# A change to a kernel

A Trainium2 kernel in raw Bass. Each change is traced through the code before it is run; then its result is given, and at the end why.

## The inputs

The reference program's inputs, by name, type and shape:

~~~text
x: float32 [4, 512, 320]
ctx_768: float32 [4, 512, 192]
L0_xattn_g1: float32 [320]
L0_xattn_be1: float32 [320]
L0_xattn_wq1: float32 [320, 1280]
L0_xattn_wk1: float32 [320, 1280]
L0_xattn_wv1: float32 [320, 1280]
L0_xattn_wo1: float32 [1280, 320]
L0_xattn_bo1: float32 [320]
L0_xattn_g2: float32 [320]
L0_xattn_be2: float32 [320]
L0_xattn_wq2: float32 [320, 1280]
L0_xattn_wk2: float32 [192, 1280]
L0_xattn_wv2: float32 [192, 1280]
L0_xattn_wo2: float32 [1280, 320]
L0_xattn_bo2: float32 [320]
L0_xattn_g3: float32 [320]
L0_xattn_be3: float32 [320]
L0_xattn_w_ff1: float32 [320, 2560]
L0_xattn_b_ff1: float32 [2560]
L0_xattn_w_ff2: float32 [1280, 320]
L0_xattn_b_ff2: float32 [320]
L1_xattn_n1_g: float32 [320]
L1_xattn_n1_b: float32 [320]
L1_xattn_q1: float32 [320, 320]
L1_xattn_k1: float32 [320, 320]
L1_xattn_v1: float32 [320, 320]
L1_xattn_o1_w: float32 [320, 320]
L1_xattn_o1_b: float32 [320]
L1_xattn_n2_g: float32 [320]
L1_xattn_n2_b: float32 [320]
L1_xattn_q2: float32 [320, 320]
L1_xattn_k2: float32 [192, 320]
L1_xattn_v2: float32 [192, 320]
L1_xattn_o2_w: float32 [320, 320]
L1_xattn_o2_b: float32 [320]
L1_xattn_n3_g: float32 [320]
L1_xattn_n3_b: float32 [320]
L1_xattn_ff_w1: float32 [320, 2560]
L1_xattn_ff_b1: float32 [2560]
L1_xattn_ff_w2: float32 [1280, 320]
L1_xattn_ff_b2: float32 [320]
L2_xattn_w_q: float32 [320, 320]
L2_xattn_w_k: float32 [320, 192]
L2_xattn_w_v: float32 [320, 192]
L2_xattn_w_k_dis: float32 [320, 192]
L2_xattn_w_v_dis: float32 [320, 192]
L2_xattn_w_gate: float32 [1, 192]
L2_xattn_b_gate: float32 [1]
L2_xattn_anat_gate_logit: float32 []
L2_xattn_dis_gate_logit: float32 []
L2_xattn_w_out: float32 [320, 320]
L2_xattn_b_out: float32 [320]
L3_xattn_Wq: float32 [320, 320]
L3_xattn_Wk: float32 [192, 320]
L3_xattn_Wv: float32 [192, 320]
L3_xattn_Wo: float32 [320, 320]
L3_xattn_bo: float32 [320]
~~~

## The kernel

This version passes the check below. Parts that the changes do not touch are left out, as marked.

~~~python
from contextlib import ExitStack
import concourse.bass as bass
from concourse import mybir
F32 = mybir.dt.float32
BF16 = mybir.dt.bfloat16
ALU = mybir.AluOpType
ACT = mybir.ActivationFunctionType
AX = mybir.AxisListType
P = 128
B = 4
N = 512
TB = N // P
D = 320
CD = 192
HEADS = 20
DFF = 1280
EPS = 1e-5
CH = [(0, 128), (128, 128), (256, 64)]
CCH = [(0, 128), (128, 64)]
UNITS = HEADS * TB
X_IN = 16
NTOK = 16
Q_PARTS = "hmhlhm"
K_PARTS = "hhmhlm"
def after(n, per, k):
    return n * per + max(k, 0)
class Memory:
    def __init__(self, nc, ctx):
        def sb(name, shape, dt=F32):
            return ctx.enter_context(nc.sbuf_tensor(name, shape, dt))
# ... lines 31 to 34 left out
        self.mixed = sb("mixed", [P, 10 * N])
# ... lines 36 to 44 left out
        self.negm = sb("negm", [P, 3, TB, 4])
        self.rec = sb("rec", [P, N])
        self.ox = sb("ox", [P, N])
        self.stats = sb("stats", [P, TB, 6])
        self.mv = sb("mv", [P, TB, 2])
# ... lines 50 to 58 left out
        self.pair = [ctx.enter_context(nc.psum_tensor(f"bank{i}", [P, 2, 512], F32)) for i in range(3)]
        self.bank = [self.pair[i // 2][:, i % 2, :] for i in range(6)]
        self.bank += [ctx.enter_context(nc.psum_tensor(f"bank{i}", [P, 512], F32)) for i in (6, 7)]
# ... lines 62 to 66 left out
        self.OB = self.bank[6]
        self.TR = self.bank[7]
class Stage:
    def __init__(self, nc, ctx, name, index, like=None, **kw):
        self.name, self.index, self.nc, self.ctx = name, index, nc, ctx
        self.sems = like.sems if like else {}
        self.first = like.first + B if like else 0
        self.kind = kw.pop("kind")
        self.prm = kw
        self.tag = name
        self.w_in = ctx.enter_context(nc.semaphore(f"{name}_w_in"))
    def sem(self, what):
        if what not in self.sems:
            self.sems[what] = self.ctx.enter_context(self.nc.semaphore(f"{self.name}_{what}"))
        return self.sems[what]
def program(nc, io):
    with ExitStack() as ctx:
        M = Memory(nc, ctx)
        stats, mv, vare, rstd, xn, xcopy = (ctx.enter_context(nc.semaphore(n)) for n in ("stats", "mv", "vare", "rstd", "xn", "xcopy"))
        x_done = ctx.enter_context(nc.semaphore("x_done"))
        consts = ctx.enter_context(nc.semaphore("consts"))
        consts0 = ctx.enter_context(nc.semaphore("consts0"))
        x_out = ctx.enter_context(nc.semaphore("x_out"))
        def att(name, i, big, ln, cross, **kw):
            return Stage(nc, ctx, name, i, kind="att", big=big, ln=ln, cross=cross, dh=64 if big else 16, group=2 if big else 4, **kw)
        ff0 = Stage(nc, ctx, "s2", 2, kind="ff", ln=True, cross=False, gelu=ACT.Gelu_apprx_tanh, **io["L0f"])
        wide = att("s0", 0, True, True, False, **io["L0a"])
# ... lines 94 to 105 left out
        NX = B * TB
        def hold(eng, sem, value):
            eng.wait_ge(sem, value)
        def start(eng, s, b):
            hold(eng, x_done, after(b, TB, (s.index * B - s.first) * TB + X_IN))
        def views(s):
            v = {}
            p = s.prm
            if s.kind == "ff":
# ... lines 115 to 118 left out
                return v
            if s.kind == "att" and p["big"]:
                nk = 2 if p["cross"] else 3
                v["wv"] = M.weights[:, 0:nk * 1280].rearrange("p (c f) -> p c f", c=nk)
# ... lines 123 to 153 left out
        V = {s.name: views(s) for s in stages}
        def kv_chunks(s):
            return CCH if s.prm["cross"] else CH
        def out_chunks(s):
            return [(P * c, P) for c in range(10)] if s.kind == "ff" or s.prm.get("big") else CH
        def load_weights(sp, s):
            start(sp, s, s.first)
            p, v, n = s.prm, V[s.name], 0
            w_in = s.w_in
            def load(dst, src):
                nonlocal n
                sp.dma_start(dst, src).then_inc(w_in, 16)
                n += 1
            def load_chunks(dst, src, chunks):
                full = len([1 for _, w in chunks if w == P])
                load(dst[:, 0:full, :], src[0:full * P, :].rearrange("(c p) f -> p c f", p=P))
                if full < len(chunks):
                    a, w = chunks[full]
                    load(dst[0:w, full, :], src[a:a + w, :])
# ... lines 173 to 177 left out
            if s.kind == "att":
                load_chunks(v["wv"], p["wv"], kv_chunks(s))
                if not p["big"]:
                    load_chunks(v["wq"], p["wq"], CH)
                    load_chunks(v["wk"], p["wk"], kv_chunks(s))
# ... lines 183 to 193 left out
        G = {}
        o = 0
        def take(name, n, pattern=None, **kw):
            nonlocal o
            ap = M.heads[:, o:o + n]
            G[name] = ap.rearrange(pattern, **kw) if pattern else ap
            o += n
# ... lines 201 to 219 left out
        LN_BATCHES = sum(s.prm["ln"] for s in stages) * B
        def overall(s, b):
            return b + (s.index * B - s.first)
        def norm_dve(dve, n, batch):
            for t in range(TB):
                nc.vector.bn_stats(M.stats[:, t, :], M.x[:, batch * TB + t, :]).then_inc(stats, 1)
            hold(dve, stats, after(n, TB, TB))
            for t in range(TB):
                nc.vector.bn_aggr(M.mv[:, t, :], M.stats[:, t, :]).then_inc(mv, 1)
            dve.wait_ge(rstd, after(n, 1, 1))
            for t in range(TB):
                nc.vector.tensor_scalar(M.xn[:, t, :], M.x[:, batch * TB + t, :], M.mv[:, t, 0:1], M.rstd[:, t:t + 1],
                                        ALU.subtract, ALU.mult).then_inc(xn, 1)
        def norm_pool(pool, n):
            hold(pool, mv, after(n, TB, TB))
            nc.gpsimd.tensor_scalar(M.vare[:, :], M.mv[:, :, 1], EPS, 1.0, ALU.add, ALU.mult).then_inc(vare, 1)
            hold(pool, vare, after(n, 1, 1))
            nc.gpsimd.tensor_tensor(M.rstd[:, :], M.vare[:, :], M.mhalf[:, :], ALU.pow).then_inc(rstd, 1)
        def norm_next_dve(dve, s, b):
            if s.prm["ln"]:
                norm_dve(dve, overall(s, b) + 1, (b + 1 - s.first) % B)
        def copy_pool(batch):
            for t in range(TB):
                nc.gpsimd.tensor_copy(M.xn[:, t, :], M.x[:, batch * TB + t, :]).then_inc(xcopy, 1)
        def norm_next_pool(pool, s, b):
            if s.prm["ln"]:
                norm_pool(pool, overall(s, b) + 1)
            else:
                hold(pool, s.sem("in_ps" + s.tag), after(b - s.first, n_in(s), 3))
                copy_pool((b + 1 - s.first) % B)
        def inputs_pe(pe, s, b):
            if s.prm["ln"]:
                hold(pe, xn, after(overall(s, b), TB, TB))
            else:
                hold(pe, xcopy, after(overall(s, b) - LN_BATCHES, TB, TB))
            k = 0
            for a, w in CH:
                if k >= 2:
                    hold(pe, s.sem("in_evac" + s.tag), after(b - s.first, n_in(s), k - 1))
                for t in range(TB):
                    last = nc.tensor.transpose(M.PJ[k % 2][0:w, t * P:t * P + P], M.xn[:, t, a:a + w], M.ident[:, :])
                last.then_inc(s.sem("in_ps" + s.tag), 1)
                k += 1
            if s.prm["cross"]:
                pe.wait_ge(s.sem("ctx_in" + s.tag), after(b - s.first, 16, 16))
                for a, w in CCH:
                    hold(pe, s.sem("in_evac" + s.tag), after(b - s.first, n_in(s), k - 1))
                    for t in range(TB):
                        last = nc.tensor.transpose(M.PJ[k % 2][0:w, t * P:t * P + P], M.ctx_in[:, t, a:a + w], M.ident[:, :])
                    last.then_inc(s.sem("in_ps" + s.tag), 1)
                    k += 1
        def n_in(s):
            return 5 if s.prm["cross"] else 3
        def inputs_act(act, s, b):
            k = 0
            for c, (a, w) in enumerate(CH):
                act.wait_ge(s.sem("in_ps" + s.tag), after(b - s.first, n_in(s), k + 1))
                if s.prm["ln"]:
                    if c == 0:
                        act.wait_ge(s.w_in, 16 * s.n_loads)
                    ins = nc.scalar.activation(M.hT[0:w, c, :], M.PJ[k % 2][0:w, :], ACT.Identity,
                                               bias=M.b_col[0:w, c:c + 1], scale=M.g_col[0:w, c:c + 1])
                else:
                    ins = nc.scalar.copy(M.hT[0:w, c, :], M.PJ[k % 2][0:w, :])
                ins.then_inc(s.sem("in_evac" + s.tag), 1)
                k += 1
            if s.prm["cross"]:
                for c, (a, w) in enumerate(CCH):
                    act.wait_ge(s.sem("in_ps" + s.tag), after(b - s.first, n_in(s), k + 1))
                    nc.scalar.copy(M.cT[0:w, c, :], M.PJ[k % 2][0:w, :]).then_inc(s.sem("in_evac" + s.tag), 1)
                    k += 1
        def kvT(s):
            return M.cT if s.prm["cross"] else M.hT
        def out_pe(pe, s, b):
            v, chunks = V[s.name], out_chunks(s)
            nch = len(chunks)
            if s.kind == "gated" or not s.prm.get("big", True):
                for c, (a, w) in enumerate(chunks):
                    if c >= 2:
                        hold(pe, s.sem("ot"), after(b, nch, c - 1))
                    for t in range(TB):
                        last = nc.tensor.transpose(M.PJ[c % 2][0:w, t * P:t * P + P], v["On"][:, t, a:a + w], M.ident[:, :])
                    last.then_inc(s.sem("ot_ps"), 1)
            if not s.prm.get("big"):
                pe.wait_ge(s.sem("ot"), after(b, nch, nch))
            for t in range(TB):
                if t >= 2:
                    pe.wait_ge(x_done, after(b, TB, (s.index * B - s.first) * TB + X_IN + t - 1))
                for c, (a, w) in enumerate(chunks):
                    if s.prm.get("big") and t == 0 and c in (nch - 2, nch - 1):
                        pe.wait_ge(s.sem("on"), after(b, PAIRS, PAIRS if c == nch - 1 else PAIRS - 1))
                    last = nc.tensor.matmul(M.SM[t % 2][:, 0:D], v["OT"][0:w, c, t * P:t * P + P], v["wo"][0:w, c, :],
                                            start=c == 0, stop=c == nch - 1)
                last.then_inc(s.sem("y"), 1)
        def out_act(act, s, b):
            v, chunks = V[s.name], out_chunks(s)
            for c, (a, w) in enumerate(chunks):
                act.wait_ge(s.sem("ot_ps"), after(b, len(chunks), c + 1))
                nc.scalar.copy(v["OT"][0:w, c, :], M.PJ[c % 2][0:w, :]).then_inc(s.sem("ot"), 1)
        def out_dve(dve, s, b):
            for t in range(TB):
                dve.wait_ge(s.sem("y"), after(b, TB, t + 1))
                nc.vector.tensor_tensor(M.ysum[:, t % 2, :], M.SM[t % 2][:, 0:D], M.bo_row[:, :], ALU.add).then_inc(s.sem("ysum"), 1)
                dve.wait_ge(s.sem("ysum"), after(b, TB, t + 1))
                nc.vector.tensor_tensor(M.x[:, (b - s.first) * TB + t, :], M.ysum[:, t % 2, :], M.x[:, (b - s.first) * TB + t, :],
                                        ALU.add).then_inc(x_done, 1)
        def v_slices(s):
            return [(0, 8), (8, 8), (16, 4)] if s.prm["big"] else [(0, 20)]
        def values_pe(pe, s, b, t):
            v, dh, sl, kv = V[s.name], s.prm["dh"], v_slices(s), kv_chunks(s)
            if t == 0:
                pe.wait_ge(s.w_in, 16 * s.n_loads)
                hold(pe, s.sem("in_evac" + s.tag), after(b - s.first, n_in(s), n_in(s)))
            for j, (h0, nh) in enumerate(sl):
                k = t * len(sl) + j
                if k >= 2:
                    pe.wait_ge(s.sem("v"), after(b, TB * len(sl), k - 1))
                for c, (a, w) in enumerate(kv):
                    last = nc.tensor.matmul(M.PJ[k % 2][:, 0:nh * dh], kvT(s)[0:w, c, t * P:t * P + P],
                                            v["wv"][0:w, c, h0 * dh:(h0 + nh) * dh], start=c == 0, stop=c == len(kv) - 1)
                last.then_inc(s.sem("v_ps"), 1)
        def values_act(act, s, b, t):
            v, dh, sl = V[s.name], s.prm["dh"], v_slices(s)
            for j, (h0, nh) in enumerate(sl):
                k = t * len(sl) + j
                act.wait_ge(s.sem("v_ps"), after(b, TB * len(sl), k + 1))
                nc.scalar.copy(v["V"][:, t, h0:h0 + nh, 0:dh],
                               M.PJ[k % 2][:, 0:nh * dh].rearrange("p (h d) -> p h d", h=nh)).then_inc(s.sem("v"), 1)
        def stack_pe(pe, s, b):
            v = V[s.name]
            pe.wait_ge(s.w_in, 16 * s.n_loads)
            hold(pe, s.sem("in_evac" + s.tag), after(b - s.first, n_in(s), n_in(s)))
            for k in range(6):
                c, (a, w) = k // 2, CH[k // 2]
                if k == 4:
                    hold(pe, s.sem("rest"), after(b, 6, 4))
                    for t in range(TB):
                        values_pe(pe, s, b, t)
                    hold(pe, s.sem("v"), after(b, TB, TB))
                elif k >= 2:
                    pe.wait_ge(s.sem("rest"), after(b, 6, k - 1))
                wt, src, ch = (v["wq"], M.hT, CH) if k % 2 == 0 else (v["wk"], kvT(s), kv_chunks(s))
                for e, (_, ew) in enumerate(ch):
                    last = nc.tensor.matmul(M.PJ[k % 2][0:w, :], wt[0:ew, e, a:a + w], src[0:ew, e, :], start=e == 0, stop=e == len(ch) - 1)
                last.then_inc(s.sem("qk_ps"), 1)
        def stack_act(act, s, b):
            v = V[s.name]
            for k in range(6):
                w = CH[k // 2][1]
                if k == 4:
                    for t in range(TB):
                        values_act(act, s, b, t)
                act.wait_ge(s.sem("qk_ps"), after(b, 6, k + 1))
                if k >= 2:
                    act.wait_ge(s.sem(f"stack{k % 2}"), after(b, 3 * 96, 96 * (k // 2)))
                nc.scalar.copy(v["parts"][0:w, k % 2, 0, :], M.PJ[k % 2][0:w, :]).then_inc(s.sem("hi"), 1)
        def stack_dve(dve, s, b, ks):
            v = V[s.name]
            for k in ks:
                w = CH[k // 2][1]
                dve.wait_ge(s.sem("hi"), after(b, 6, k + 1))
                if k >= 2:
                    dve.wait_ge(s.sem("lo"), after(b, 6, k - 1))
                nc.vector.tensor_tensor(v["rest"][0:w, k % 2, :], M.PJ[k % 2][0:w, :], v["parts"][0:w, k % 2, 0, :],
                                        ALU.subtract).then_inc(s.sem("rest"), 1)
        def stack_pool(pool, s, b):
            v = V[s.name]
            for k in range(6):
                w = CH[k // 2][1]
                hold(pool, s.sem("rest"), after(b, 6, k + 1))
                if k >= 2:
                    hold(pool, s.sem(f"stack{k % 2}"), after(b, 3 * 96, 96 * (k // 2)))
                nc.gpsimd.tensor_copy(v["parts"][0:w, k % 2, 1, :], v["rest"][0:w, k % 2, :]).then_inc(s.sem("mid"), 1)
                hold(pool, s.sem("mid"), after(b, 6, k + 1))
                nc.gpsimd.tensor_tensor(v["parts"][0:w, k % 2, 2, :], v["rest"][0:w, k % 2, :], v["parts"][0:w, k % 2, 1, :],
                                        ALU.subtract).then_inc(s.sem("lo"), 1)
        def stack_sync(sp, s, b):
            v = V[s.name]
            for k in range(6):
                c, (a, w) = k // 2, CH[k // 2]
                nh = w // 16
                dst, order = (v["QS"], Q_PARTS) if k % 2 == 0 else (v["KS"], K_PARTS)
                sp.wait_ge(s.sem("lo"), after(b, 6, k + 1))
                for j, part in enumerate(order):
                    sp.dma_start(dst[16 * j:16 * j + 16, 8 * c:8 * c + nh, :],
                                 v["parts"][0:w, k % 2, "hml".index(part), :]).then_inc(s.sem(f"stack{k % 2}"), 16)
        PAIRS = HEADS // 2
        STEPS = PAIRS * TB
        def slot_loads(u):
            return u // 2
        def project_pe(pe, s, b, u, which):
            v = V[s.name]
            ch = CH if which == "q" else kv_chunks(s)
            src = M.hT if which == "q" else kvT(s)
            off = 0 if which == "q" else 3
            if which == "q":
                pe.wait_ge(s.sem(f"wqk{u % 2}"), after(b, 16 * PAIRS // 2, 16 * (slot_loads(u) + 1)))
                pe.wait_ge(s.sem("k_evac"), after(b, PAIRS, u))
                pe.wait_ge(s.sem("rcp"), after(b, 4 * PAIRS, 4 * (u - 3)))
            else:
                pe.wait_ge(s.sem("q_evac"), after(b, PAIRS, u + 1))
            for e, (_, ew) in enumerate(ch):
                last = nc.tensor.matmul(M.TR[:, :], v["wqk"][0:ew, u % 2, off + e, :], src[0:ew, e, :], start=e == 0, stop=e == len(ch) - 1)
            last.then_inc(s.sem(which + "_ps"), 1)
        def project_act(act, s, b, u, which):
            v = V[s.name]
            act.wait_ge(s.sem(which + "_ps"), after(b, PAIRS, u + 1))
            act.wait_ge(s.sem("st"), after(b, STEPS, TB * (u - 2)))
            act.wait_ge(s.sem("rows"), after(b, STEPS, TB * (u - 1)))
            nc.scalar.copy(v["QT" if which == "q" else "KT"][:, u % 3, :], M.TR[:, :])
            nc.scalar.copy(v["QB" if which == "q" else "KB"][:, u % 2, :], M.TR[:, :]).then_inc(s.sem(which + "_evac"), 1)
        def rows_pe(pe, s, b, u, i):
            v = V[s.name]
            if i == 0:
                pe.wait_ge(s.sem("q_evac"), after(b, PAIRS, u + 1))
                pe.wait_ge(s.sem("k_evac"), after(b, PAIRS, u + 1))
                pe.wait_ge(s.sem("nm_hi"), after(b, PAIRS, u))
            pe.wait_ge(s.sem("max"), after(b, STEPS, TB * u + i))
            for g in range(2):
                strip = slice(64 * g, 64 * g + 64)
                last = nc.tensor.matmul(M.ROWS[:, g, :], v["QB"][strip, u % 2, i * P:i * P + P], v["KB"][strip, u % 2, :], start=True, stop=True)
            last.then_inc(s.sem("rows"), 1)
        def rowmax_dve(dve, s, b, u, i):
            if i == 0:
                dve.wait_ge(s.sem("nm_ps"), after(b, PAIRS, u - 1))
            dve.wait_ge(s.sem("rows"), after(b, STEPS, TB * u + i + 1))
            nc.vector.tensor_reduce(M.negm[:, u % 2, i, 0:2], M.ROWS[:, :, :], AX.X, ALU.max, negate=True).then_inc(s.sem("max"), 1)
        def max_dve(dve, s, b, u, t, group, slots):
            if t == 0:
                dve.wait_ge(s.sem("nm_ps"), after(b, UNITS // group, u - slots + 1))
            dve.wait_ge(s.sem("rows"), after(b, UNITS, group * u + t + 1))
            nc.vector.tensor_reduce(M.negm[:, u % slots, t % TB, t // TB:t // TB + 1], M.SM[t % 2][:, :], AX.X, ALU.max,
                                    negate=True).then_inc(s.sem("max"), 1)
        def negm_pe(pe, s, b, u):
            pe.wait_ge(s.sem("max"), after(b, STEPS, TB * u + TB))
            for qb in range(TB):
                last = nc.tensor.transpose(M.SM[0][0:2, qb * P:qb * P + P], M.negm[:, u % 2, qb, 0:2], M.ident[:, :])
            last.then_inc(s.sem("nm_ps"), 1)
        def negm_act(act, s, b, u):
            act.wait_ge(s.sem("nm_ps"), after(b, PAIRS, u + 1))
            act.wait_ge(s.sem("st"), after(b, STEPS, TB * (u - 1)))
            for g in range(2):
                last = nc.scalar.copy(M.nmT[64 * g:64 * g + 2, u % 2, :], M.SM[0][0:2, :])
            last.then_inc(s.sem("nm_hi"), 1)
        def columns_pe(pe, s, b, u, i):
            v, out = V[s.name], M.COLS[i % 2]
            pe.wait_ge(s.sem("exp"), after(b, STEPS, TB * u + i - 1))
            for g in range(2):
                strip = slice(64 * g, 64 * g + 64)
                nc.tensor.matmul(out[:, g, :], v["KT"][strip, u % 3, i * P:i * P + P], v["QT"][strip, u % 3, :], start=True, stop=False)
            if i == 0:
                pe.wait_ge(s.sem("nm_hi"), after(b, PAIRS, u + 1))
            for g in range(2):
                strip = slice(64 * g, 64 * g + 34)
                last = nc.tensor.matmul(out[:, g, :], M.sel[strip, :], M.nmT[strip, u % 2, :], start=False, stop=True)
            last.then_inc(s.sem("st"), 1)
        def pairexp_act(act, s, b, u, i):
            v = V[s.name]
            act.wait_ge(s.sem("st"), after(b, STEPS, TB * u + i + 1))
            if i == 0:
                act.wait_ge(s.sem("av"), after(b, PAIRS, u - 1))
                act.wait_ge(s.sem("psum"), after(b, PAIRS, u - 1))
            nc.scalar.activation(v["probs"][u % 2][:, :, i, :], M.COLS[i % 2][:, :, :], ACT.Exp,
                                 scale=float(s.prm["dh"]) ** -0.5).then_inc(s.sem("exp"), 1)
        def exp_act(act, s, b, k):
            v, h, kb = V[s.name], k // TB, k % TB
            slots = len(v["probs"])
            act.wait_ge(s.sem("st"), after(b, UNITS, k + 1))
            if kb == 0:
                act.wait_ge(s.sem("av"), after(b, HEADS // s.prm["group"], (h - slots) // s.prm["group"] + 1))
            nc.scalar.activation(v["probs"][h % slots][:, kb, :], M.ST[k % 2][:, :], ACT.Exp,
                                 scale=float(s.prm["dh"]) ** -0.5).then_inc(s.sem("exp"), 1)
        def pairmix_pe(pe, s, b, u, kb):
            v = V[s.name]
            if kb == 0:
                pe.wait_ge(s.sem("exp"), after(b, STEPS, TB * (u + 1)))
                pe.wait_ge(s.sem("ob"), after(b, PAIRS, u))
            for g in range(2):
                last = nc.tensor.matmul(M.OB[64 * g:64 * g + 64, :], v["V"][:, kb, 2 * u + g, :], v["probs"][u % 2][:, g, kb, :],
                                        start=kb == 0, stop=kb == TB - 1)
            if kb == TB - 1:
                last.then_inc(s.sem("av"), 1)
        def mix_pe(pe, s, b, u, kb):
            v, n = V[s.name], s.prm["group"]
            w = P // n
            if kb == 0:
                pe.wait_ge(s.sem("exp"), after(b, UNITS, n * TB * (u + 1)))
                pe.wait_ge(s.sem("ob"), after(b, HEADS // n, u))
            for g in range(n):
                h = n * u + g
                last = nc.tensor.matmul(M.OB[w * g:w * g + w, :], v["V"][:, kb, h, :], v["probs"][h % len(v["probs"])][:, kb, :],
                                        start=kb == 0, stop=kb == TB - 1)
            if kb == TB - 1:
                last.then_inc(s.sem("av"), 1)
        def psum_pool(pool, s, b, u):
            v = V[s.name]
            pr, ps = v["probs"][u % 2], v["psum"][:, u % 2, :, :]
            pool.wait_ge(s.sem("den"), after(b, PAIRS, u - 1))
            pool.wait_ge(s.sem("exp"), after(b, STEPS, TB * u + 2))
            nc.gpsimd.tensor_tensor(ps, pr[:, :, 0, :], pr[:, :, 1, :], ALU.add).then_inc(s.sem("part"), 1)
            pool.wait_ge(s.sem("part"), after(b, 2 * PAIRS, 2 * u + 1))
            pool.wait_ge(s.sem("exp"), after(b, STEPS, TB * u + 3))
            nc.gpsimd.tensor_tensor(ps, ps, pr[:, :, 2, :], ALU.add).then_inc(s.sem("part"), 1)
            pool.wait_ge(s.sem("part"), after(b, 2 * PAIRS, 2 * u + 2))
            pool.wait_ge(s.sem("exp"), after(b, STEPS, TB * u + 4))
            nc.gpsimd.tensor_tensor(ps, ps, pr[:, :, 3, :], ALU.add).then_inc(s.sem("psum"), 1)
        def sums_pe(pe, s, b, u):
            v = V[s.name]
            pe.wait_ge(s.sem("psum"), after(b, PAIRS, u + 1))
            pe.wait_ge(s.sem("k_evac"), after(b, PAIRS, min(u + 4, PAIRS)))
            pe.wait_ge(s.sem("rcp"), after(b, 4 * PAIRS, 4 * u))
            for g in range(2):
                last = nc.tensor.matmul(M.TR[64 * g:64 * g + 64, :], M.ones[:, :], v["psum"][:, u % 2, g, :], start=True, stop=True)
            last.then_inc(s.sem("den"), 1)
        def recip_dve(dve, s, b, u, j):
            c = slice(j * P, j * P + P)
            if j == 0:
                dve.wait_ge(s.sem("den"), after(b, PAIRS, u + 1))
                dve.wait_ge(s.sem("on"), after(b, PAIRS, u))
            nc.vector.reciprocal(M.rec[:, c], M.TR[:, c]).then_inc(s.sem("rcp"), 1)
        def divide_dve(dve, s, b, u):
            v = V[s.name]
            dve.wait_ge(s.sem("rcp"), after(b, 4 * PAIRS, 4 * u + 4))
            dve.wait_ge(s.sem("ob"), after(b, PAIRS, u + 1))
            nc.vector.tensor_tensor(v["OT"][:, u, :], v["OT"][:, u, :], M.rec[:, :], ALU.mult).then_inc(s.sem("on"), 1)
        def evac_act(act, s, b, u):
            v, n = V[s.name], s.prm["group"]
            act.wait_ge(s.sem("av"), after(b, HEADS // n, u + 1))
            if s.prm["big"]:
                nc.scalar.copy(v["OT"][:, u, :], M.OB[:, :]).then_inc(s.sem("ob"), 1)
            else:
                act.wait_ge(s.sem("ox_ps"), after(b, HEADS // n, u))
                nc.scalar.copy(M.ox[:, :], M.OB[:, :]).then_inc(s.sem("ob"), 1)
        def wide_pe(pe, s, b):
            pe.wait_ge(s.sem("in_evac" + s.tag), after(b - s.first, n_in(s), n_in(s)))
            project_pe(pe, s, b, 0, "q")
            values_pe(pe, s, b, 0)
            project_pe(pe, s, b, 0, "k")
            values_pe(pe, s, b, 1)
            rows_pe(pe, s, b, 0, 0)
            project_pe(pe, s, b, 1, "q")
            rows_pe(pe, s, b, 0, 1)
            values_pe(pe, s, b, 2)
            rows_pe(pe, s, b, 0, 2)
            project_pe(pe, s, b, 1, "k")
            rows_pe(pe, s, b, 0, 3)
            values_pe(pe, s, b, 3)
            pe.wait_ge(s.sem("v"), after(b, 3 * TB, 3 * TB))
            for u in range(PAIRS):
                more, far = u + 1 < PAIRS, u + 2 < PAIRS
                if far:
                    project_pe(pe, s, b, u + 2, "q")
                negm_pe(pe, s, b, u)
                if u:
                    pairmix_pe(pe, s, b, u - 1, 0)
                    pairmix_pe(pe, s, b, u - 1, 1)
                columns_pe(pe, s, b, u, 0)
                if more:
                    rows_pe(pe, s, b, u + 1, 0)
                if far:
                    project_pe(pe, s, b, u + 2, "k")
                columns_pe(pe, s, b, u, 1)
                if more:
                    rows_pe(pe, s, b, u + 1, 1)
                if u:
                    pairmix_pe(pe, s, b, u - 1, 2)
                    pairmix_pe(pe, s, b, u - 1, 3)
                    sums_pe(pe, s, b, u - 1)
                columns_pe(pe, s, b, u, 2)
                if more:
                    rows_pe(pe, s, b, u + 1, 2)
                columns_pe(pe, s, b, u, 3)
                if more:
                    rows_pe(pe, s, b, u + 1, 3)
            for kb in range(TB):
                pairmix_pe(pe, s, b, PAIRS - 1, kb)
            sums_pe(pe, s, b, PAIRS - 1)
        def wide_act(act, s, b):
            project_act(act, s, b, 0, "q")
            values_act(act, s, b, 0)
            project_act(act, s, b, 0, "k")
            values_act(act, s, b, 1)
            project_act(act, s, b, 1, "q")
            values_act(act, s, b, 2)
            project_act(act, s, b, 1, "k")
            values_act(act, s, b, 3)
            for u in range(PAIRS):
                far = u + 2 < PAIRS
                negm_act(act, s, b, u)
                if far:
                    project_act(act, s, b, u + 2, "q")
                pairexp_act(act, s, b, u, 0)
                if far:
                    project_act(act, s, b, u + 2, "k")
                pairexp_act(act, s, b, u, 1)
                if u:
                    evac_act(act, s, b, u - 1)
                pairexp_act(act, s, b, u, 2)
                pairexp_act(act, s, b, u, 3)
            evac_act(act, s, b, PAIRS - 1)
        def wide_dve(dve, s, b):
            for i in range(TB):
                rowmax_dve(dve, s, b, 0, i)
            for u in range(PAIRS):
                for i in range(TB):
                    if u + 1 < PAIRS:
                        rowmax_dve(dve, s, b, u + 1, i)
                    if u and i in (1, 2):
                        recip_dve(dve, s, b, u - 1, 2 * i - 2)
                        recip_dve(dve, s, b, u - 1, 2 * i - 1)
                if u:
                    divide_dve(dve, s, b, u - 1)
            for j in range(TB):
                recip_dve(dve, s, b, PAIRS - 1, j)
            divide_dve(dve, s, b, PAIRS - 1)
        def wide_pool(pool, s, b):
            for u in range(PAIRS):
                psum_pool(pool, s, b, u)
        FOURS = HEADS // 4
        def rows4_pe(pe, s, b, u, t):
            v = V[s.name]
            h, qb = 4 * u + t // TB, t % TB
            if t == 0 and u % 2 == 0:
                for k in range(2):
                    hold(pe, s.sem(f"stack{k}"), after(b, 3 * 96, 96 * (u // 2 + 1)))
            pe.wait_ge(s.sem("max"), after(b, UNITS, 16 * u + t - 1))
            nc.tensor.matmul(M.SM[t % 2][:, :], v["QS"][0:96, h, qb * P:qb * P + P], v["KS"][0:96, h, :],
                             start=True, stop=True).then_inc(s.sem("rows"), 1)
        def negm4_pe(pe, s, b, u):
            pe.wait_ge(s.sem("max"), after(b, UNITS, 16 * u + 16))
            pe.wait_ge(s.sem("nm_lo"), after(b, FOURS, u))
            for qb in range(TB):
                last = nc.tensor.transpose(M.TR[0:4, qb * P:qb * P + P], M.negm[:, u % 3, qb, :], M.ident[:, :])
            last.then_inc(s.sem("nm_ps"), 1)
        def negm4_act(act, s, b, u):
            act.wait_ge(s.sem("nm_ps"), after(b, FOURS, u + 1))
            if u >= 2:
                act.wait_ge(s.sem(f"nm{u % 2}"), after(b, 32 * (3 - u % 2), 32 * (u // 2)))
            nc.scalar.copy(M.nmT[0:4, u % 2, :], M.TR[0:4, :]).then_inc(s.sem("nm_hi"), 1)
        def negm4_dve(dve, s, b, u):
            dve.wait_ge(s.sem("nm_hi"), after(b, FOURS, u + 1))
            nc.vector.tensor_tensor(M.nmT[32:36, u % 2, :], M.TR[0:4, :], M.nmT[0:4, u % 2, :], ALU.subtract).then_inc(s.sem("nm_lo"), 1)
        def negm4_sync(sp, s, b, u):
            v = V[s.name]
            sp.wait_ge(s.sem("nm_lo"), after(b, FOURS, u + 1))
            for row, part in ((96, 0), (97, 32)):
                sp.dma_start(v["QS"][row:row + 1, 4 * u:4 * u + 4, :], M.nmT[part:part + 4, u % 2, :]).then_inc(s.sem(f"nm{u % 2}"), 16)
        def columns4_pe(pe, s, b, u, t):
            v = V[s.name]
            h, kb = 4 * u + t // TB, t % TB
            if t == 0:
                pe.wait_ge(s.sem(f"nm{u % 2}"), after(b, 32 * (3 - u % 2), 32 * (u // 2 + 1)))
            pe.wait_ge(s.sem("exp"), after(b, UNITS, 16 * u + t - 1))
            nc.tensor.matmul(M.ST[t % 2][:, :], v["KS"][0:98, h, kb * P:kb * P + P], v["QS"][0:98, h, :],
                             start=True, stop=True).then_inc(s.sem("st"), 1)
        def turn4_pe(pe, s, b, u):
            pe.wait_ge(s.sem("ob"), after(b, FOURS, u + 1))
            pe.wait_ge(s.sem("on"), after(b, FOURS, u))
            for t in range(TB):
                last = nc.tensor.transpose(M.PJ[0][:, t * P:t * P + P], M.ox[:, t * P:t * P + P], M.ident[:, :])
            last.then_inc(s.sem("ox_ps"), 1)
        def divide4_dve(dve, s, b, u):
            v = V[s.name]
            out = M.PJ[0][:, :].rearrange("p (t g d) -> p t g d", t=TB, g=4)
            rec = M.rec[:, 0:16].rearrange("p (t g) -> p t g", t=TB)
            dve.wait_ge(s.sem("ox_ps"), after(b, FOURS, u + 1))
            nc.vector.reciprocal(rec, out[:, :, :, 16]).then_inc(s.sem("rcp"), 1)
            dve.wait_ge(s.sem("rcp"), after(b, FOURS, u + 1))
            nc.vector.tensor_tensor(v["On"][:, :, 64 * u:64 * u + 64].rearrange("p t (g d) -> p t g d", g=4), out[:, :, :, 0:16],
                                    rec.unsqueeze(3).broadcast_to([P, TB, 4, 16]), ALU.mult).then_inc(s.sem("on"), 1)
        def narrow_pe(pe, s, b):
            for t in range(16):
                rows4_pe(pe, s, b, 0, t)
            for t in range(16):
                rows4_pe(pe, s, b, 1, t)
                if t == 1:
                    negm4_pe(pe, s, b, 0)
            for u in range(FOURS):
                for t in range(16):
                    columns4_pe(pe, s, b, u, t)
                    if t == 2 and u + 1 < FOURS:
                        negm4_pe(pe, s, b, u + 1)
                    if u + 2 < FOURS:
                        rows4_pe(pe, s, b, u + 2, t)
                    if u and t in (1, 3, 5, 7):
                        mix_pe(pe, s, b, u - 1, t // 2)
                    if u and t == 11:
                        turn4_pe(pe, s, b, u - 1)
            for kb in range(TB):
                mix_pe(pe, s, b, FOURS - 1, kb)
            turn4_pe(pe, s, b, FOURS - 1)
            hold(pe, s.sem("on"), after(b, FOURS, FOURS))
        def narrow_act(act, s, b):
            negm4_act(act, s, b, 0)
            for u in range(FOURS):
                for t in range(16):
                    exp_act(act, s, b, 16 * u + t)
                    if t == 2 and u + 1 < FOURS:
                        negm4_act(act, s, b, u + 1)
                    if u and t == 8:
                        evac_act(act, s, b, u - 1)
            evac_act(act, s, b, FOURS - 1)
        def narrow_dve(dve, s, b):
# ... lines 723 to 730 left out
            for u in range(FOURS):
                for t in range(16):
                    if u + 2 < FOURS:
                        max_dve(dve, s, b, u + 2, t, 16, 3)
                    if t == 3 and u + 1 < FOURS:
                        negm4_dve(dve, s, b, u + 1)
                    if u and t == 13:
                        divide4_dve(dve, s, b, u - 1)
            divide4_dve(dve, s, b, FOURS - 1)
        def attention_pe(pe, s):
            for b in range(s.first, s.first + B):
                inputs_pe(pe, s, b)
                start(pe, s, b)
                if s.prm["big"]:
                    wide_pe(pe, s, b)
                else:
                    stack_pe(pe, s, b)
                    narrow_pe(pe, s, b)
                out_pe(pe, s, b)
        def attention_act(act, s):
            for b in range(s.first, s.first + B):
                inputs_act(act, s, b)
                start(act, s, b)
                if s.prm["big"]:
                    wide_act(act, s, b)
                else:
                    stack_act(act, s, b)
                    narrow_act(act, s, b)
                    out_act(act, s, b)
        def attention_dve(dve, s):
            start(dve, s, s.first)
            v = V[s.name]
            if not s.prm["big"]:
                nc.vector.memset(v["V"][:, :, :, 16:32], 1.0)
                nc.vector.memset(v["KS"][96:98, :, :], 1.0)
            for b in range(s.first, s.first + B):
                start(dve, s, b)
                if s.prm["big"]:
                    wide_dve(dve, s, b)
                else:
# ... lines 771 to 775 left out
        def attention_pool(pool, s):
            for b in range(s.first, s.first + B):
                start(pool, s, b)
                if s.kind == "att" and not s.prm["big"]:
                    stack_pool(pool, s, b)
                if s.kind == "att" and s.prm["big"]:
                    wide_pool(pool, s, b)
                norm_next_pool(pool, s, b)
        def load_context(sp, s, b):
            sp.dma_start(M.ctx_in[:, :, :], io["ctx"][bass.ts(b - s.first, N), :].rearrange("(t p) d -> p t d", p=P)
                         ).then_inc(s.sem("ctx_in" + s.tag), 16)
        def attention_sync(sp, s):
            load_weights(sp, s)
            for b in range(s.first, s.first + B):
                start(sp, s, b)
                if s.prm["cross"]:
                    load_context(sp, s, b)
                if s.prm["big"]:
                    for u in range(PAIRS):
                        sp.wait_ge(s.sem("k_ps"), after(b, PAIRS, u - 1))
# ... lines 796 to 801 left out
        NF = DFF // P
# ... lines 803 to 818 left out
        def ff_act(act, s):
            v = V[s.name]
            for b in range(s.first, s.first + B):
                inputs_act(act, s, b)
                start(act, s, b)
                for j in range(NF):
                    act.wait_ge(s.sem("g_ps"), after(b, NF, j + 1))
                    if j >= 2:
                        act.wait_ge(s.sem("ot"), after(b, NF, j - 1))
                    nc.scalar.activation(v["gate"][:, j % 2, :], M.ST[j % 2][:, :], s.prm["gelu"],
                                         bias=M.b1_col[:, NF + j:NF + j + 1]).then_inc(s.sem("gelu"), 1)
        def ff_dve(dve, s):
            v = V[s.name]
            for b in range(s.first, s.first + B):
                start(dve, s, b)
                dve.wait_ge(s.w_in, 16 * s.n_loads)
                for j in range(NF):
                    dve.wait_ge(s.sem("gelu"), after(b, NF, j + 1))
                    dve.wait_ge(s.sem("a_ps"), after(b, NF, j + 1))
                    nc.vector.scalar_tensor_tensor(out=v["OT"][:, j, :], in0=M.PJ[j % 2][:, :], scalar=M.b1_col[:, j:j + 1],
                                                   in1=v["gate"][:, j % 2, :], op0=ALU.add, op1=ALU.mult).then_inc(s.sem("ot"), 1)
                norm_next_dve(dve, s, b)
                out_dve(dve, s, b)
        def gated_pe(pe, s):
            v = V[s.name]
            A, Bk = M.ST[0], M.ST[1]
            for b in range(s.first, s.first + B):
# ... lines 846 to 867 left out
                for src, wt, first in (("ctD", "wvd", True), ("ctA", "wv", False)):
                    for e, (_, w) in enumerate(CCH):
                        last = nc.tensor.matmul(M.SM[1][:, 0:D], G[src][0:w, e, :], G[wt][0:w, e, :],
                                                start=first and e == 0, stop=(not first) and e == 1)
                last.then_inc(s.sem("v_ps"), 1)
                pe.wait_ge(s.sem("qp"), after(b, 5, 5))
                pe.wait_ge(s.sem("kbd"), after(b, 4, 4))
                pe.wait_ge(s.sem("vbd"), after(b, 4, 4))
                def scores(qb):
                    if qb:
                        pe.wait_ge(s.sem("sub"), after(b, 2 * TB, 2 * qb))
                    for c in range(5):
                        last = nc.tensor.matmul((A if c < 4 else Bk)[:, (c % 4) * P:(c % 4) * P + P], G["QP"][:, c, qb * P:qb * P + P],
                                                G["Kbd"][:, c, :], start=True, stop=True)
                    last.then_inc(s.sem("s_ps"), 1)
                scores(0)
                for qb in range(TB):
# ... lines 885 to 892 left out
                    if qb:
                        pe.wait_ge(s.sem("on"), after(b, TB, qb))
                    for c in range(5):
                        last = nc.tensor.matmul(M.OB[:, c * 64:c * 64 + 64], G["PT"][:, c, :], G["Vbd"][:, c, :], start=True, stop=True)
                    last.then_inc(s.sem("o_ps"), 1)
                pe.wait_ge(s.sem("on"), after(b, TB, TB))
                out_pe(pe, s, b)
        def gated_act(act, s):
            v = V[s.name]
            for b in range(s.first, s.first + B):
                inputs_act(act, s, b)
                start(act, s, b)
                for c in range(5):
                    act.wait_ge(s.sem("qp_ps"), after(b, 5, c + 1))
                    nc.scalar.copy(G["QP"][:, c, :], M.PJ[c % 2][:, :]).then_inc(s.sem("qp"), 1)
                act.wait_ge(s.sem("arg"), after(b, 2, 2))
                nc.scalar.activation(G["gv"][:, 4:6], G["gv"][:, 2:4], ACT.Exp, scale=-1.0).then_inc(s.sem("ge"), 1)
                def exponential(qb):
                    act.wait_ge(s.sem("sub"), after(b, 2 * TB, 2 * qb + 2))
                    nc.scalar.activation(G["S"][:, qb % 2, :, :], G["S"][:, qb % 2, :, :], ACT.Exp,
                                         scale=float(s.prm["dh"]) ** -0.5).then_inc(s.sem("e"), 1)
                exponential(0)
                for qb in range(TB):
                    act.wait_ge(s.sem("pt_ps"), after(b, TB, qb + 1))
                    nc.scalar.copy(G["PT"][:, 0:4, :], M.PJ[0][:, :].rearrange("p (c n) -> p c n", c=4)).then_inc(s.sem("pt"), 1)
                    nc.scalar.copy(G["PT"][:, 4, :], M.PJ[1][:, 0:P]).then_inc(s.sem("pt"), 1)
                    if qb + 1 < TB:
                        exponential(qb + 1)
                    act.wait_ge(s.sem("o_ps"), after(b, TB, qb + 1))
                    nc.scalar.copy(v["On"][:, qb, :], M.OB[:, 0:D]).then_inc(s.sem("on"), 1)
                out_act(act, s, b)
        def gated_dve(dve, s):
# ... lines 925 to 937 left out
            for b in range(s.first, s.first + B):
# ... lines 939 to 961 left out
                dve.wait_ge(ch, after(b, 3 + 3 * TB, 3))
                nc.vector.reciprocal(gv[:, 8:10], gv[:, 6:8]).then_inc(s.sem("gate"), 1)
                for qb in range(TB):
                    dve.wait_ge(s.sem("s_ps"), after(b, TB, qb + 1))
# ... lines 966 to 973 left out
                        nc.vector.tensor_tensor(G["S"][:, qb % 2, g0:g0 + ng, :], src.rearrange("p (g k) -> p g k", k=NTOK),
                                                G["mx"][:, g0:g0 + ng].unsqueeze(2).broadcast_to([P, ng, NTOK]), ALU.subtract).then_inc(s.sem("sub"), 1)
                    dve.wait_ge(s.sem("e"), after(b, TB, qb + 1))
                    nc.vector.reduce_sum(G["sum"][:, :], G["S"][:, qb % 2, :, :], AX.X).then_inc(ch, 1)
                    dve.wait_ge(ch, after(b, 3 + 3 * TB, 3 + 3 * qb + 1))
                    nc.vector.reciprocal(G["fac"][:, :], G["sum"][:, :]).then_inc(ch, 1)
                    dve.wait_ge(ch, after(b, 3 + 3 * TB, 3 + 3 * qb + 2))
                    dve.wait_ge(s.sem("gate"), after(b, 1, 1))
# ... lines 982 to 984 left out
                    nc.vector.tensor_tensor(G["S"][:, qb % 2, :, :], G["S"][:, qb % 2, :, :], G["sum"][:, :].unsqueeze(2).broadcast_to([P, 40, NTOK]),
                                            ALU.mult).then_inc(s.sem("p"), 1)
                norm_next_dve(dve, s, b)
                out_dve(dve, s, b)
        def simple_sync(sp, s):
            load_weights(sp, s)
            if s.prm["cross"]:
                for b in range(s.first, s.first + B):
                    start(sp, s, b)
                    load_context(sp, s, b)
        block = ctx.enter_context(nc.Block())
        @block.sync
        def _(sp):
            sp.dma_start(M.x[:, :, :], io["x"].rearrange("(t p) d -> p t d", p=P)).then_inc(x_done, X_IN)
            for s in stages:
                (attention_sync if s.kind == "att" else simple_sync)(sp, s)
            sp.wait_ge(x_done, X_IN + len(stages) * NX)
            sp.dma_start(io["out"].rearrange("(t p) d -> p t d", p=P), M.x[:, :, :]).then_inc(x_out, 16)
            sp.wait_ge(x_out, 16)
# ... lines 1004 to 1027 left out
        def _(pe):
            pe.wait_ge(consts, 3)
            for s in stages:
                {"att": attention_pe, "ff": ff_pe, "gated": gated_pe}[s.kind](pe, s)
        @block.scalar
        def _(act):
            act.wait_ge(consts0, 3)
            for s in stages:
                {"att": attention_act, "ff": ff_act, "gated": gated_act}[s.kind](act, s)
        @block.vector
        def _(dve):
            dve.wait_ge(consts0, 3)
            for s in stages:
                if s.index == 0:
                    start(dve, s, 0)
                    norm_dve(dve, 0, 0)
                {"att": attention_dve, "ff": ff_dve, "gated": gated_dve}[s.kind](dve, s)
def kernel(**inputs):
# ... lines 1046 to 1050 left out
    def arr(name):
        return np.asarray(inputs[name])
    def put(name, a):
        a = np.ascontiguousarray(a)
        arrays[name] = a
        return nc.dram_tensor(name, a.shape, mybir.dt.from_np(a.dtype), kind="ExternalInput").ap()
    def pairs(tag, wq, wk):
        nk = -(-wk.shape[0] // P)
        out = np.zeros((10, P, 3 + nk, P), wq.dtype)
        for w, off in ((wq, 0), (wk, 3)):
            for c in range(-(-w.shape[0] // P)):
                rows = w[c * P:(c + 1) * P]
                out[:, 0:rows.shape[0], off + c, :] = rows.reshape(rows.shape[0], 10, P).transpose(1, 0, 2)
        return put(tag, out.reshape(10 * P, (3 + nk) * P))
    def spread(tag, w):
        out = np.zeros((w.shape[0], HEADS, 32), w.dtype)
        out[:, :, 0:16] = w.reshape(w.shape[0], HEADS, 16)
        return put(tag, out.reshape(w.shape[0], HEADS * 32))
    def columns(a):
        out = np.zeros((-(-a.size // P), P), a.dtype)
        out.reshape(-1)[0:a.size] = a.reshape(-1)
        return out.T
    def by_dimension(w):
        return np.concatenate([w[:, a:a + n].reshape(-1, n // 16, 16).transpose(0, 2, 1).reshape(-1, n) for a, n in CH], 1)
    def plain(prefix, **names):
        order = {"g": columns, "be": columns, "b1": columns, "wq": by_dimension, "wk": by_dimension}
        return {k: put(f"in_{prefix}{v}", order.get(k, lambda a: a)(arr(prefix + v))) for k, v in names.items()}
    L0, L1, L2, L3 = "L0_xattn_", "L1_xattn_", "L2_xattn_", "L3_xattn_"
    io = {
# ... lines 1080 to 1096 left out
        "out": nc.dram_tensor("out_0", (B * N, D), F32, kind="ExternalOutput").ap(),
# ... lines 1098 to 1102 left out
~~~

## The check

Each version is built for the chip and then run in the instruction-level simulator with its race detector on. The run must end, and the outputs must be finite and agree with the reference within bounds. A version can fail by a data race, a semaphore race, a deadlock, NaN or inf, wrong values, a read of memory that it has not written, or a refusal by the build. The simulator fills memory that was never written with NaN and refuses most reads of bytes that still belong to an earlier tile.

## Change 1, to the kernel above

~~~diff
--- before.py
+++ after.py
@@ -415,7 +415,7 @@
             if which == "q":
                 pe.wait_ge(s.sem(f"wqk{u % 2}"), after(b, 16 * PAIRS // 2, 16 * (slot_loads(u) + 1)))
                 pe.wait_ge(s.sem("k_evac"), after(b, PAIRS, u))
-                pe.wait_ge(s.sem("rcp"), after(b, 4 * PAIRS, 4 * (u - 3)))
+                pe.wait_ge(s.sem("den_sb"), after(b, PAIRS, u - 3))
             else:
                 pe.wait_ge(s.sem("q_evac"), after(b, PAIRS, u + 1))
             for e, (_, ew) in enumerate(ch):
@@ -527,16 +527,20 @@
             v = V[s.name]
             pe.wait_ge(s.sem("psum"), after(b, PAIRS, u + 1))
             pe.wait_ge(s.sem("k_evac"), after(b, PAIRS, min(u + 4, PAIRS)))
-            pe.wait_ge(s.sem("rcp"), after(b, 4 * PAIRS, 4 * u))
+            pe.wait_ge(s.sem("den_sb"), after(b, PAIRS, u))
             for g in range(2):
                 last = nc.tensor.matmul(M.TR[64 * g:64 * g + 64, :], M.ones[:, :], v["psum"][:, u % 2, g, :], start=True, stop=True)
             last.then_inc(s.sem("den"), 1)
         def recip_dve(dve, s, b, u, j):
             c = slice(j * P, j * P + P)
             if j == 0:
-                dve.wait_ge(s.sem("den"), after(b, PAIRS, u + 1))
+                dve.wait_ge(s.sem("den_sb"), after(b, PAIRS, u + 1))
                 dve.wait_ge(s.sem("on"), after(b, PAIRS, u))
-            nc.vector.reciprocal(M.rec[:, c], M.TR[:, c]).then_inc(s.sem("rcp"), 1)
+            nc.vector.reciprocal(M.rec[:, c], M.ox[:, c]).then_inc(s.sem("rcp"), 1)
+        def den_act(act, s, b, u):
+            act.wait_ge(s.sem("den"), after(b, PAIRS, u + 1))
+            act.wait_ge(s.sem("rcp"), after(b, 4 * PAIRS, 4 * u))
+            nc.scalar.copy(M.ox[:, :], M.TR[:, :]).then_inc(s.sem("den_sb"), 1)
         def divide_dve(dve, s, b, u):
             v = V[s.name]
             dve.wait_ge(s.sem("rcp"), after(b, 4 * PAIRS, 4 * u + 4))
@@ -615,8 +619,11 @@
                 if u:
                     evac_act(act, s, b, u - 1)
                 pairexp_act(act, s, b, u, 2)
+                if u:
+                    den_act(act, s, b, u - 1)
                 pairexp_act(act, s, b, u, 3)
             evac_act(act, s, b, PAIRS - 1)
+            den_act(act, s, b, PAIRS - 1)
         def wide_dve(dve, s, b):
             for i in range(TB):
                 rowmax_dve(dve, s, b, 0, i)
@@ -624,10 +631,12 @@
                 for i in range(TB):
                     if u + 1 < PAIRS:
                         rowmax_dve(dve, s, b, u + 1, i)
-                    if u and i in (1, 2):
-                        recip_dve(dve, s, b, u - 1, 2 * i - 2)
-                        recip_dve(dve, s, b, u - 1, 2 * i - 1)
+                    if u and i == 2:
+                        recip_dve(dve, s, b, u - 1, 0)
+                        recip_dve(dve, s, b, u - 1, 1)
                 if u:
+                    recip_dve(dve, s, b, u - 1, 2)
+                    recip_dve(dve, s, b, u - 1, 3)
                     divide_dve(dve, s, b, u - 1)
             for j in range(TB):
                 recip_dve(dve, s, b, PAIRS - 1, j)
~~~

### Trace

1. Hunks in order.
 - `project_pe`: the "q" wait moves from `rcp` to `den_sb`, count `u - 3`. It guards PSUM bank `M.TR`.
 - `sums_pe`: wait `rcp` 4u becomes `den_sb` u. It guards `M.TR`.
 - `recip_dve`: waits for `den_sb` u+1 instead of `den`, and reads `M.ox` instead of `M.TR`.
 - New `den_act`: ScalarE copies `M.TR` to `M.ox`, waits on `den` and `rcp`, increments `den_sb`.
 - `wide_act`: `den_act(u-1)` sits between `pairexp_act` 2 and 3, and one more call follows the last `evac_act`.
 - `wide_dve`: column blocks 0 and 1 of the reciprocal move to i == 2, blocks 2 and 3 to after the i loop, before the divide.

2. Operands. `M.ox` is `sb("ox", [P, N])`, fp32 by default, 512 columns. `M.TR` is bank 7, [P, 512] fp32, one bank. ScalarE may read PSUM and write SBUF, and VectorE reading SBUF is legal. `c = slice(j * P, j * P + P)` for j 0..3 covers 0..511. No buffer is added. `den_sb` is one more semaphore, made once through `sem()` in a dictionary that `like` stages share. The names visible in the code fall below the 256 on the core, of which some are reserved.

3. Who writes `M.ox` before the first read? For u=0, `sums_pe(0)` writes `TR[0:64]` and `TR[64:128]`, all 512 columns, and its last matmul raises `den` to 1. TensorE matmuls complete in program order, so that increment covers both. `den_act(0)` waits for `den` 1 and copies all 128 partitions. `den_sb` becomes 1 on completion of the copy. `recip_dve(0, 0)` waits `den_sb` 1. Blocks 1 to 3 follow on the same in-order VectorE queue behind that wait. Every byte read is written and ordered.

4. Can the next copy overwrite `M.ox` while VectorE reads it? `den_act(u)` waits `rcp` 4u. At u=1 that is 4: all four blocks of pair 0. At u=5 it is 20, at u=9 it is 36. Could increments of pair u itself fill that count early? Those need `den_sb` u+1, which only `den_act(u)` gives, so `rcp` cannot pass 4u first. Batch b+1, u=0 waits 40(b+1), the total of all earlier batches. Closed by `act.wait_ge(s.sem("rcp"), after(b, 4 * PAIRS, 4 * u))`.

5. `M.ox` is also used by the narrow stages: `evac_act` writes it, `turn4_pe` transposes it. Narrow to wide: `wide_act` runs after `start(act, s, b)`, which needs all `x_done` of the stage before. Those additions follow `out_pe`, which PE issues after the last `turn4_pe`. The printed `hold(pe, s.sem("on"), ...)` there also needs `divide4_dve`, hence `ox_ps`. Wide to narrow: `x_done` follows `y`, whose last terms follow `on` 10, hence `rcp` 40 and every read of `ox`. Both directions are ordered. Part of `views` is left out, so an alias there cannot be inspected; the printed lines show none.

6. Overwriting `M.TR` while ScalarE copies it. PE sequence: iteration u issues `project q(u+2)`, `project k(u+2)`, then `sums(u-1)`.
 - After `sums(0)` in iteration 1 comes q(4) in iteration 2: its wait is `den_sb` 4-3 = 1, so `den_act(0)` has read the bank.
 - Middle, `sums(4)` in iteration 5, then q(8) in iteration 6: `den_sb` 5, meaning copies 0..4 are finished.
 - Last q is q(9) in iteration 7, after `sums(5)`: waits 6.
 - `sums(7)` in iteration 8 has no q before it; `sums(6)` was the previous TR write, and the wait is `den_sb` 7. `sums(8)` waits 8, `sums(9)` waits 9.
 - Next batch q(0): `max(k, 0)` gives 10(b+1), so `den_act(9)` is finished.
 The bank-conflict question gets the same answer: VectorE no longer touches TR in this stage, and ScalarE's own two users, `project_act` and `den_act`, share one FIFO.

7. Does `sums_pe(u)` overwrite a projection not evacuated? `k_evac` min(u+4, 10) is kept: in iteration 1, `sums(0)` waits 4, i.e. k(3), issued just before. The increment rides on the second TR copy in `project_act`, behind the first on the same queue.

8. Did the removed `rcp` waits order anything else? `v["psum"]` reuse is guarded by `den` in `psum_pool`, unchanged. `M.rec` is guarded by `on` u at j=0 and by `rcp` 4u+4 in `divide_dve`. `OT` and `OB` go by `av`, `ob`, `on`. A later stage's first TR write also follows `x_done`, which as in step 5 implies every `rcp`, and so every `den_act`. Nothing loses its order.

9. Deadlock, first trips. ACT u=0: no `den_act`. DVE u=0: rowmax of pair 1, no reciprocal. PE u=1: q(3) waits `den_sb` 0, negm(1), mixes 0,0 and 0,1, columns(1,0), rows(2,0), k(3), columns(1,1), rows(2,1), mixes, `sums(0)`: `psum` 1, `k_evac` 4, `den_sb` 0. ACT u=1: exps 0 and 1, `evac_act(0)`, exp 2, then `den_act(0)`: `den` 1 and `rcp` 0. PE issued `sums(0)` before columns(1,2), so it is on the way. DVE u=1: rowmax(2,0), (2,1), (2,2), then `recip(0,0)` waits `den_sb` 1. Could rowmax(2,2) hold up ACT? rows(2,2) needs only `max` 10, from rowmax(2,1), and exp(1,2) needs only columns(1,2). No cycle.

10. Middle trip u=5. `recip(4,0)` waits `den_sb` 5, from `den_act(4)`, behind exp(5,2). `den_act(4)` waits `rcp` 16: blocks of pair 3, which DVE issued in iteration 4 before its divide(3). Those were behind rowmax(5,3), fed by rows(5,3), which PE issues at the end of iteration 4. rows(5,3) needs `max` 23 from rowmax(5,2), before it. divide(3) waits `ob` 4, from `evac_act(3)` in ACT iteration 4. PE's columns(5,3) waits `exp` 22, i.e. exp(5,1), which is ahead of `den_act(4)`. negm(6) in PE iteration 6 waits `max` 28, rowmax(6,3), delayed behind `recip(4,1)` but reachable. Then `pairexp(5,3)` comes after `den_act(4)`, and none of `den_act(4)`'s needs include it.

11. Last trip and tail. u=9: no rowmax. `recip(8,0)` waits `den_sb` 9 from `den_act(8)`, which needs `rcp` 32 (pair 7, DVE iteration 8) and `den` 9. After the loop PE mixes pair 9 on `exp` 40 and `ob` 9, then `sums(9)` waits `den_sb` 9. ACT: `evac_act(9)`, then `den_act(9)` on `den` 10 and `rcp` 36. DVE: blocks 2 and 3 of pair 8 reach 36, divide(8), then `recip(9,0)` on `den_sb` 10 and `on` 9. Per batch: `den_sb` 10, `rcp` 40, matching the multipliers PAIRS and 4*PAIRS.

12. Is each block reciprocated exactly once? u-1 from 0 to 8: 0 and 1 at i == 2, 2 and 3 after the loop; pair 9 all in the tail. The divide follows all four. The fp32 copy carries the same denominators, so values hold.

13. Semaphore races: `den_sb` is raised by ScalarE alone and `rcp` by VectorE alone, in queue order. Each wait has one producer sequence.

14. Weighing: every suspicion closed. The riskiest new access is ScalarE's write of `M.ox` over blocks VectorE may still read, closed by the `rcp` 4u wait. Next is the TR overwrite by q(u), closed by `den_sb` u-3. The forecast is a pass.

Verdict before the run: it passes the check (chance of passing: 94 in 100).

### Result

The version failed with a data race.

~~~text
RaceCondition: Single-core race (core 0)
READ(mixed) without proper synchronization with prior op WRITE(mixed) which is DVE instruction #92, but this READ is only synchronized with DVE instructions through #91.
Prior Instruction I-23223 : DVE TensorTensor wait:S[s0_ob]>=8 out=[dt.float32@mixed_set+3584:[[5120, 128], [1, 512]]] in=[dt.float32@mixed_set+3584:[[5120, 128], [1, 512]], dt.float32@rec_set:[[512, 128], [1, 512]]] op=AluOpType.mult  update:S[s0_on]++1
Current Instruction I-3011 :  PE Matmult out=[dt.float32@bank1_set:[[1024, 128], [1, 320]]] in=[dt.float32@weights_set+6080:[[10944, 128], [1, 320]], dt.float32@mixed_set+3584:[[5120, 128], [1, 128]]] start_tensor_calc=False stop_tensor_calc=False tile_size=(128, 128) tile_position=(0, 0) 
~~~

## Trying a fix

The matmul reads `mixed` at 3584 = 7 * 512, chunk 7 of `v["OT"]` in `out_pe`, before it is ordered after DVE #92, the multiply of `divide_dve(7)` (`s0_ob` >= 8). `out_pe` waits on `on` only for chunks 8 and 9. Formerly `sums_pe(9)` waited for `rcp` 36; the reciprocals of pair 8 follow `divide_dve(7)` on the VectorE queue. Its replacement, `den_sb` 9, follows `den_act(8)`, which waits only for `rcp` 32. That is `recip_dve(7, 3)`, DVE #91, just ahead of the divide. Step 8 missed this. Chunk 7 needs `on` 8; chunks 0 to 6 precede pair 7's reciprocals. A wait in `out_pe` supplies it at the read; restoring `rcp` in `sums_pe` would undo the change.

~~~diff
--- before.py
+++ after.py
@@ -307,6 +307,6 @@
                     pe.wait_ge(x_done, after(b, TB, (s.index * B - s.first) * TB + X_IN + t - 1))
                 for c, (a, w) in enumerate(chunks):
-                    if s.prm.get("big") and t == 0 and c in (nch - 2, nch - 1):
-                        pe.wait_ge(s.sem("on"), after(b, PAIRS, PAIRS if c == nch - 1 else PAIRS - 1))
+                    if s.prm.get("big") and t == 0 and c >= nch - 3:
+                        pe.wait_ge(s.sem("on"), after(b, PAIRS, PAIRS - (nch - 1 - c)))
                     last = nc.tensor.matmul(M.SM[t % 2][:, 0:D], v["OT"][0:w, c, t * P:t * P + P], v["wo"][0:w, c, :],
                                             start=c == 0, stop=c == nch - 1)
~~~

Chunks 7, 8 and 9 now wait for `on` 8, 9 and 10 of their batch, so each read follows its divide; later token blocks follow on the same queue. `on` is raised by VectorE alone, and `divide_dve(7)` needs nothing from `out_pe`, so no cycle arises. The other orders that `rcp` gave PE concern `M.TR` and chunks 0 to 6 of `OT`, now guarded by `den_sb`. An alias of `M.ox` in the left-out part of `views` remains a small risk. Chance of passing: 93 in 100.

The patched version passed the check.

The pass confirms that ordering chunk 7 after its divide suffices; the patched version was not run on a chip. This cures the fault: the wait for `on` 8 holds back a read that nothing else ordered, and only a start of chunk 7 before that divide is given up. "restoring `rcp` in `sums_pe` would undo the change" is too strong: it takes back one line, and the copy to `M.ox` stays.

## Why change 1 failed

A cross-engine read needs a wait that implies the write's completion; the rule is from the code and the run. Before the change, `recip_dve(8, 0)` waited `on` 8, so the `rcp` count that PE met in its last `sums_pe` covered divides 0 to 7. The Trainium skill's architecture page calls unsynchronised access a real hazard, so a chip could read undivided values; how often was not tested.

The trace in hindsight. Step 8 failed. It asked whether "the removed `rcp` waits" ordered anything else and answered "`OT` and `OB` go by `av`, `ob`, `on`" and "Nothing loses its order." It assumed that every PE read of `OT` waits for `on`, without opening `out_pe`. The printed condition `c in (nch - 2, nch - 1)` shows that chunks 0 to 7 had no wait of their own; the patched version gives chunk 7 one.

Step 11 had listed `den_sb` 9 and `rcp` 32 and did not join them to the reads after the loop: they imply only `on` 7.

Step 14's "every suspicion closed" falls with step 8. The counts in steps 3, 4, 6, 7 and 9 to 11 agree with the code on recount; they settle `M.ox`, `M.TR` and progress, not `OT`. Step 10 puts all the blocks of pair 3 behind `rowmax` (5,3), but blocks 0 and 1 stand before it, at `i == 2`; `rcp` 16 needs block 3, which is behind it, so the answer on deadlock holds.

To carry over. When a wait on one engine's semaphore is replaced by a wait on a relaying engine's, recompute the highest instruction of the first engine that it still implies, and check each later read or write that has no wait of its own, here the unguarded `OT` chunks in `out_pe`.
